# A change to a kernel

A Trainium2 kernel in raw Bass. Each change is traced through the code before it is run; then its result is given, and at the end why.

## The inputs

From the reference program:

~~~python
kernel_name = 'mk_gnn_preln_d1_gnn_r32_480b9d'
_drawn_inputs = setup_inputs
def setup_inputs(seed: int=0):
    np.random.seed(seed)
    _w = jnp.asarray
    def _rec_inputs():
        import jax
        import jax.numpy as jnp
        _gk = jax.random.key(seed)
        x = -0.000202 + 1 * jax.random.normal(jax.random.fold_in(_gk, 1), (50000, 128), jnp.float32)
        src = jax.random.randint(jax.random.fold_in(_gk, 2), (50000,), 0, 50000, jnp.int32)
        dst = jax.random.randint(jax.random.fold_in(_gk, 3), (50000,), 0, 50000, jnp.int32)
        _o = jnp.argsort(dst, stable=True)
        src = src[_o]
        dst = dst[_o]
        edge_type_32 = jax.random.randint(jax.random.fold_in(_gk, 12), (50000,), 0, 32, jnp.int32)
        edge_weight1 = jax.random.uniform(jax.random.fold_in(_gk, 13), (50000, 1), jnp.float32, 0.0, 0.999998)
        return (x, src, dst, edge_type_32, edge_weight1)
    x, src, dst, edge_type_32, edge_weight1 = _rec_inputs()
    def _L0_gnn_setup():
        import jax, jax.numpy as jnp
        import numpy as np
        N, E, D, F, R, B = (50000, 50000, 128, 128, 32, 8)
        key = jax.random.key(seed)
        ks = jax.random.split(key, 9)
        h = jax.random.normal(ks[0], (N, D), dtype=jnp.float32)
        src = jax.random.randint(ks[1], (E,), 0, N, dtype=jnp.int32)
        dst = jax.random.randint(ks[2], (E,), 0, N, dtype=jnp.int32)
        etype = jax.random.randint(ks[3], (E,), 0, R, dtype=jnp.int32)
        norm = jax.random.uniform(ks[4], (E, 1), dtype=jnp.float32)
        weight = jax.random.normal(ks[5], (B, D, F), dtype=jnp.float32) * (2.0 / (D + F)) ** 0.5
        w_comp = jax.random.normal(ks[6], (R, B), dtype=jnp.float32) * (2.0 / (R + B)) ** 0.5
        loop_weight = jax.random.normal(ks[7], (D, F), dtype=jnp.float32) * (2.0 / (D + F)) ** 0.5
        h_bias = jnp.zeros((F,), dtype=jnp.float32)
        return {'h': h, 'src': src, 'dst': dst, 'etype': etype, 'norm': norm, 'weight': weight, 'w_comp': w_comp, 'loop_weight': loop_weight, 'h_bias': h_bias}
    _L0_gnn_all = _L0_gnn_setup()
    _L0_gnn_in = {k: v for k, v in _L0_gnn_all.items() if k in ('weight', 'w_comp', 'loop_weight', 'h_bias')}
    del _L0_gnn_all
    return {'x': x, 'src': src, 'dst': dst, 'edge_type_32': edge_type_32, 'edge_weight1': edge_weight1, 'L0_gnn_weight': _L0_gnn_in['weight'], 'L0_gnn_w_comp': _L0_gnn_in['w_comp'], 'L0_gnn_loop_weight': _L0_gnn_in['loop_weight'], 'L0_gnn_h_bias': _L0_gnn_in['h_bias']}
def setup_inputs(seed=0):
    import zlib
    import numpy as np
    out = dict(_drawn_inputs(seed))
    spreads = {'L0_gnn_h_bias': (0.0, 0.1)}
    factors = {}
    for name, (base, spread) in spreads.items():
        noise = np.random.default_rng([zlib.crc32(name.encode()), seed]).standard_normal(out[name].shape)
        drawn = base * np.exp(spread * noise) if base else spread * noise
        out[name] = jnp.asarray(drawn.astype(out[name].dtype))
    for name, factor in factors.items():
        out[name] = (out[name] * factor).astype(out[name].dtype)
    return out
~~~

## The kernel

This version passes the check below. Parts that the changes do not touch are left out, as marked.

~~~python
from contextlib import ExitStack
import numpy as np
import concourse.bass as bass
from concourse import mybir
ALU = mybir.AluOpType
ACT = mybir.ActivationFunctionType
F32 = mybir.dt.float32
BF16 = mybir.dt.bfloat16
F16 = mybir.dt.float16
I32 = mybir.dt.int32
AX_X = mybir.AxisListType.X
P = 128
G = 4
RING = 3
TYPES = 7
EPS = 1e-5
HALVES = 2
FIRST = 8
DV = 2
NRING = 4
XRING = 8
SRING = 6
HRING = 2
HALF = P // 2
SEG_P = 104
AHEAD = 2
X_AT = 2
SEG_AT = 2
REL_AT = 6
STATS_AT = 2
STD_AT = 3
RELU_AT = 4
TURN_AT = 5
SUMS_AT = 6
OUT_AT = 5
MODE_STORE = 40
SPAN = 8
CROWD_STEP = 18
ROW_STEPS = 9
def sweep(eng, count, step, ring=RING, peel=5, first=0):
    for g in range(first, count):
        step(g, g // ring, g % ring)
def hold(eng, passed):
    eng.sem_inc(passed, 1)
def round_before(n, q, k=1, ring=RING):
    return n + (q - k) // ring
def round_after(n, q, ring=RING):
    return n + (q + 1) // ring
def beyond(g, n):
    return isinstance(g, int) and g >= n
def is_before(g, n):
    return isinstance(g, int) and g < n
def tiles_of(edges):
    return -(-edges // (P * G)) * G
def pad_node(nodes):
    return -(-nodes // P) * P
def build_layer(nc, x, src, dst_cols, dst, dst_next, type_rows, norm, dst_far, weight, mix_weight, loop_weight, bias, out):
    N, D = x.shape
    NT = src.shape[1]
    NG = NT // G
    EP = NT * P
    B = weight.shape[0]
    R = mix_weight.shape[0] // G
    F = loop_weight.shape[1]
    NW = -(-N // P)
    LAST = N - (NW - 1) * P
    NGW = -(-NW // G)
    SEG = SEG_P * HALVES
    FRONT = P
    BINS = NGW * G + SPAN
    STEPS = NGW + SUMS_AT
    DST_PAD = pad_node(N)
    NODES = FRONT + EP + P
    DUMMY = NODES + (NW + 1) * P
    ROWS = DUMMY + P
    C = F + 1
    assert D == P and F == P and R * G == P and 2 * G * P <= 1024 and B == 8
    assert SEG_P < FRONT and DST_PAD == NW * P and BINS <= 511 and NG > CROWD_STEP + ROW_STEPS and NGW == NG
    msgs = nc.dram_tensor("msgs", [ROWS, C], F32, kind="Internal").ap()
    mode = nc.dram_tensor("mode", [1, 1], I32, kind="Internal").ap()
    ctx = ExitStack()
    with ctx:
        def sb(name, shape, dt=F32):
            return ctx.enter_context(nc.sbuf_tensor(name, shape, dt))
        def psum(name, shape, dt=F32):
            return ctx.enter_context(nc.psum_tensor(name, shape, dt))
        def sem(name):
            return ctx.enter_context(nc.semaphore(name))
# ... lines 89 to 112 left out
        dst_far_i = sb("dst_far_i", [P, NT], I32)
        half_off = sb("half_off", [P, NGW * G, HALVES])
        crowded = sb("crowded", [P, 1])
        crowded16 = sb("crowded16", [P, 1], F16)
# ... lines 117 to 180 left out
        hT_ps = psum("hT_ps", [P, G, P])
        mix_ps = psum("mix_ps", [P, 512])
        def product(t, base):
            high = base >= B // 2
            return y_ps[(2 * t + (0 if high else 1)) % 5][:, base % (B // 2), :]
        s_iotas = sem("s_iotas")
        passed = {e: sem(f"passed_{e}") for e in ("sp", "pool", "act", "pe", "dve")}
# ... lines 188 to 268 left out
        n_h = sem("n_h")
        n_pick = sem("n_pick")
        n_rel = sem("n_rel")
        n_hT = sem("n_hT")
        n_hT_sb = sem("n_hT_sb")
        n_y = sem("n_y")
        n_res = sem("n_res")
        n_out = [sem(f"n_out{q}") for q in range(NRING)]
        X_WIN = x[0:(NW - 1) * P, :].rearrange("(w p) d -> p w d", p=P)
        OUT_WIN = out[0:(NW - 1) * P, :].rearrange("(w p) d -> p w d", p=P)
        LAST_FULL = NW - 1 - (NGW - 1) * G
        def node_group(g, at):
            return g - at if 0 <= g - at < NGW else None
        def windows_of(k):
            return G if k < NGW - 1 else LAST_FULL + 1
        def x_loads(k):
            return 1 if k < NGW - 1 else 1 + (LAST_FULL > 0)
        block = ctx.enter_context(nc.Block())
        @block.sync
        def _(sp):
            def load_types(c):
                if c >= 2:
                    sp.wait_ge(s_hot, (c - 1) * TYPES)
                groups = min(TYPES, NG - c * TYPES)
                for j in range(G):
                    sp.dma_start(type_bc[R * j:R * j + R, c % 2, 0:groups, :],
                                 type_rows[j:j + 1, c * TYPES:c * TYPES + groups, :].to_broadcast([R, groups, P])
                                 ).then_inc(s_types[c % 2], 16)
# ... lines 297 to 302 left out
            def store_messages(g, n, q):
                sp.wait_ge(s_msg, g * G + G)
                sp.wait_ge(s_dst_col, g + 1)
                sp.dma_start(msgs[FRONT + g * G * P:FRONT + (g + 1) * G * P, :].rearrange("(p t) c -> p (t c)", t=G),
                             msg[:, q, :, :].rearrange("p t c -> p (t c)")).then_inc(s_stored[q], 16)
                if g % TYPES == 0 and (g // TYPES + 1) * TYPES < NG:
                    load_types(g // TYPES + 1)
                if g == 1:
                    load_node_constants()
            def load_node_constants():
                sp.dma_start(w_loop[:, :], loop_weight).then_inc(s_loop, 16)
                sp.dma_start(seg[SEG_P:SEG_P + 1, :, :, :, 0:F].rearrange("p q j c f -> p (q j c) f"),
                             bias.rearrange("(a b f) -> a b f", a=1, b=1).to_broadcast([1, SRING * G * HALVES, F])
                             ).then_inc(s_loop, 16)
                sp.wait_ge(s_consts, 1)
                sp.dma_start(pick[SEG_P:SEG_P + 1, :, :, :, :].rearrange("p r j c n -> p (r j) (c n)"),
                             ones[SEG_P:SEG_P + 1, :].unsqueeze(1).to_broadcast([1, HRING * G, P])).then_inc(s_loop, 16)
                sp.wait_ge(s_front, 1)
                sp.dma_start(msgs[0:FRONT, :], cz[:, :]).then_inc(s_front_st, 16)
            def load_windows(k):
                windows, q = windows_of(k), k % SRING
                if k == 0:
                    sp.wait_ge(s_start, 1)
                    sp.wait_ge(s_front_st, 16)
                last = min(k + AHEAD, NG) - 1
                for g in range(max(0, last - RING + 1) if k == 0 or last == NG - 1 else last, last + 1):
                    sp.wait_ge(s_stored[g % RING], 16 * (g // RING + 1))
                if k >= SRING:
                    sp.wait_ge(n_y, k - SRING + 1)
                _, rows = nc.values_load_multi_w_load_instructions(
                    row_tab[0:1, bass.ds(k * G, windows)], (mybir.EngineType.SP,), min_val=0, max_val=ROWS - SEG,
                    skip_runtime_bounds_check_because="a window's row is clamped to the rows of the edges")
                for j, row in enumerate(rows):
                    sp.dma_start(seg[0:SEG_P, q, j, :, :],
                                 msgs[bass.ds(row, SEG), :].rearrange("(c p) f -> p c f", c=HALVES)
                                 ).then_inc(n_seg[q], 16)
            def store_results(k):
                r = k % NRING
                sp.wait_ge(n_res, k + 1)
                if k < NGW - 1:
                    sp.dma_start(OUT_WIN[:, k * G:(k + 1) * G, :], res[:, r, :, :]).then_inc(n_out[r], 16)
                else:
                    if LAST_FULL:
                        sp.dma_start(OUT_WIN[:, k * G:k * G + LAST_FULL, :], res[:, r, 0:LAST_FULL, :]).then_inc(n_out[r], 16)
                    sp.dma_start(out[(NW - 1) * P:N, :], res[0:LAST, r, LAST_FULL, :]).then_inc(n_out[r], 16)
            for g in range(NGW + OUT_AT):
                if node_group(g, SEG_AT) is not None:
                    load_windows(g - SEG_AT)
                if g < NG:
                    store_messages(g, g // RING, g % RING)
                if g == MODE_STORE:
                    sp.wait_ge(s_mode, 1)
                    sp.dma_start(mode, mode_i[:, :]).then_inc(s_table, 16)
                if node_group(g, OUT_AT) is not None:
                    store_results(g - OUT_AT)
            for r in range(NRING):
                sp.wait_ge(n_out[r], 16 * sum(x_loads(k) for k in range(r, NGW, NRING)))
            sp.wait_ge(s_table, 16)
            compact = sp.value_load(mode, min_val=0, max_val=1)
            with sp.If(compact > 0):
# ... lines 363 to 370 left out
                def load_again(g):
                    for j in range(G):
                        sp.dma_start(seg[0:SEG_P, 0, j, :, :],
                                     msgs[bass.ds(g * (G * P) + (NODES + j * P + HALF - SEG_P), SEG), :].rearrange(
                                         "(c p) f -> p c f", c=HALVES)).then_inc(f_load, 16)
                with sp.Fori(0, NGW - 1) as g:
                    load_again(g)
                    sp.dma_start(xw[:, 0, :, :], x[bass.ds(g * (G * P), G * P), :].rearrange("(j p) d -> p j d", p=P)
# ... lines 379 to 384 left out
                    hold(sp, passed["sp"])
                g = NGW - 1
                load_again(g)
                if LAST_FULL:
                    sp.dma_start(xw[:, 0, 0:LAST_FULL, :], X_WIN[:, g * G:g * G + LAST_FULL, :]).then_inc(f_load, 16)
                sp.dma_start(xw[0:LAST, 0, LAST_FULL, :], x[(NW - 1) * P:N, :]).then_inc(f_load, 16)
                sp.wait_ge(f_res, NGW)
                if LAST_FULL:
                    sp.dma_start(OUT_WIN[:, g * G:g * G + LAST_FULL, :], res[:, 0, 0:LAST_FULL, :]).then_inc(f_out, 16)
                sp.dma_start(out[(NW - 1) * P:N, :], res[0:LAST, 0, LAST_FULL, :]).then_inc(f_out, 16)
                sp.wait_ge(f_out, 16 * (NGW - 1 + x_loads(g)))
        @block.gpsimd
        def _(pool):
# ... lines 398 to 401 left out
            def add_pair(t, r):
                pool.wait_ge(s_z, t + 1)
                nc.gpsimd.tensor_tensor(u[:, r, :], z[:, r, 0, :], z[:, r, 1, :], ALU.add).then_inc(s_u, 1)
            def dst_column(g, n, q):
                if not is_before(g, RING):
                    pool.wait_ge(s_stored[q], n * 16)
                nc.gpsimd.tensor_copy(msg[:, q, :, F:C], dst_c[:, bass.ds(g * G, G)].unsqueeze(2)).then_inc(s_dst_col, 1)
            def gains(g, q):
                if is_before(g, 1):
                    pool.wait_ge(s_norm, 16)
                pool.wait_ge(s_rstd, g + 1)
                if not is_before(g, RING):
                    pool.wait_ge(s_mix, g - (RING - 1))
                nc.gpsimd.tensor_tensor(gain[:, q, :], norm_all[:, bass.ds(g * G, G)], rstd[:, q, :],
                                        ALU.mult).then_inc(s_gain, 1)
            def relative(k):
                r, q, windows = k % NRING, k % SRING, windows_of(k)
                pool.wait_ge(n_seg[q], k // SRING * (16 * G) + 16 * windows)
                if k >= NRING:
                    pool.wait_ge(n_pick, k - (NRING - 1))
                nc.gpsimd.tensor_tensor(rel[:, r, 0:windows, :], seg[0:SEG_P, q, 0:windows, :, F],
                                        half_off[0:SEG_P, k * G:k * G + windows, :],
                                        ALU.subtract).then_inc(n_rel, 1)
            def load_x(k):
                q = k % XRING
                if k >= XRING:
                    pool.wait_ge(n_res, k - XRING + 1)
                if k < NGW - 1:
                    pool.dma_start(xw[:, q, :, :], X_WIN[:, k * G:(k + 1) * G, :]).then_inc(n_x[q], 16)
                else:
                    if LAST_FULL:
                        pool.dma_start(xw[:, q, 0:LAST_FULL, :], X_WIN[:, k * G:k * G + LAST_FULL, :]).then_inc(n_x[q], 16)
                    pool.dma_start(xw[0:LAST, q, LAST_FULL, :], x[(NW - 1) * P:N, :]).then_inc(n_x[q], 16)
            def gathers(g, n, q):
# ... lines 436 to 446 left out
                for j in range(G):
                    if g == 2 and j == G - 1:
                        add_pair(0, 0)
                    if not beyond(g, NG):
                        nc.gpsimd.indirect_dma_start(
                            xg[:, q, j, :], None, x, bass.IndirectOffsetOnAxis(ap=idx[:, q, j:j + 1], axis=0)
                        ).then_inc(s_gather[q * G + j], 16)
                    if j == 2 and 3 <= g < NG + 2:
                        gains(g - 2, (q - 2) % RING)
                    if g == 3 and j < G - 1:
                        add_pair(j + 1, (j + 1) % RING)
                    if 4 <= g < NG + 3:
                        add_pair(g * G + (j - 3 * G), (q * G + j) % RING)
                if 2 <= g < NG + 2:
                    if is_before(g, 3):
                        pool.wait_ge(s_dst_c, 16)
                    dst_column(g - 2, round_before(n, q, 2), (q - 2) % RING)
                if node_group(g, X_AT) is not None:
                    load_x(g - X_AT)
                if node_group(g, REL_AT) is not None:
                    relative(g - REL_AT)
            sweep(pool, NGW + REL_AT, gathers)
            pool.wait_ge(s_table, 16)
            compact = pool.value_load(mode, min_val=0, max_val=1)
# ... lines 471 to 475 left out
                    nc.gpsimd.indirect_dma_start(
                        ccur[:, :], None, msgs, bass.IndirectOffsetOnAxis(ap=cidx[:, :], axis=0)).then_inc(c_cur, 16)
                    pool.wait_ge(c_new, t + 1)
                    hold(pool, passed["pool"])
                    nc.gpsimd.indirect_dma_start(
                        msgs, bass.IndirectOffsetOnAxis(ap=cidx[:, :], axis=0), ccur[:, :], None).then_inc(c_st, 16)
                    pool.wait_ge(c_st, t * 16 + 16)
        @block.scalar
        def _(act):
            def scale_bases(g, q, j):
                t, r = g * G + j, (q * G + j) % RING
                if j == 0:
                    act.wait_ge(s_mix, g + 1)
                if not is_before(g, 1) or j >= RING:
                    act.wait_ge(s_a, g * (2 * G) + 2 * (j - RING + 1))
                act.wait_ge(s_y_high, t + 1)
                nc.scalar.activation(z[:, r, 2, :], product(t, B // 2), ACT.Copy,
                                     scale=mix[:, q, j, B // 2:B // 2 + 1]).then_inc(s_z_high, 1)
                act.wait_ge(s_y, t + 1)
                for b in range(2):
                    ins = nc.scalar.activation(z[:, r, b, :], product(t, b), ACT.Copy, scale=mix[:, q, j, b:b + 1])
                ins.then_inc(s_z, 1)
            def group_means(g, n, q):
                if not is_before(g, RING):
                    act.wait_ge(s_hT, g - (RING - 1))
                    act.wait_ge(s_std, g - (RING - 1))
                    act.wait_ge(s_relu, g * G - (RING - 1) * G)
                for j in range(DV, G):
                    act.wait_ge(s_gather[q * G + j], n * 16 + 16)
                    nc.scalar.activation(h[:, q, j, :], xg[:, q, j, :], ACT.Copy, scale=-1.0 / D,
                                         accum_out=neg_mean[:, q, j:j + 1]).then_inc(s_mean_act, 1)
            def group_squares(g, q):
                for j in range(DV, G):
                    act.wait_ge(s_mean_act, g * (G - DV) + (j - DV + 1))
                    nc.scalar.activation(h[:, q, j, :], xg[:, q, j, :], ACT.Square, bias=neg_mean[:, q, j:j + 1],
                                         accum_out=squares[:, q, j - DV:j - DV + 1]).then_inc(s_squares, 1)
            def window_std(k):
                r = k % NRING
                act.wait_ge(n_mv, k + 1)
                if k >= NRING:
                    act.wait_ge(n_rstd, k - (NRING - 1))
                nc.scalar.activation(nstd[:, r, :], nmv[:, r, :, 1], ACT.Sqrt, bias=eps_col[:, 0:1]).then_inc(n_std, 1)
            def window_relu(k, j):
                r, q, v = k % NRING, k % XRING, k % HRING
                if j == 0:
                    act.wait_ge(n_shift, k + 1)
                    if k >= HRING:
                        act.wait_ge(n_hT, k - (HRING - 1))
                ins = nc.scalar.activation(hw[:, v, j, :], xw[:, q, j, :], ACT.Relu, bias=shift[:, r, j:j + 1],
                                           scale=nrstd[:, r, j:j + 1])
                if j == windows_of(k) - 1:
                    ins.then_inc(n_h, 1)
            def window_hT(k):
                act.wait_ge(n_hT, k + 1)
                if k >= HRING:
                    act.wait_ge(n_y, k - (HRING - 1))
                nc.scalar.activation(hwT[:, k % HRING, :, :], hT_ps[:, :, :], ACT.Copy).then_inc(n_hT_sb, 1)
            def step(g, n, q):
                here = g < NG
                def mixing(j):
                    if 1 <= g <= NG:
                        scale_bases(g - 1, (q - 1) % RING, j)
                def normalised(tiles):
                    for j in tiles:
                        nc.scalar.activation(h[:, q, j, :], xg[:, q, j, :], ACT.Relu,
                                             bias=neg_mean[:, q, j:j + 1]).then_inc(s_relu, 1)
                def window(j):
                    k = node_group(g, RELU_AT)
                    if k is not None and j < windows_of(k):
                        window_relu(k, j)
                mixing(0)
                if here:
                    act.wait_ge(s_mean, g + 1)
                    act.wait_ge(s_squares, (g + 1) * (G - DV))
                    if not is_before(g, RING):
                        act.wait_ge(s_hT, g - (RING - 1))
                    normalised(range(0, G // 2))
                    if not is_before(g, RING):
                        act.wait_ge(s_rstd, g - (RING - 1))
                    nc.scalar.activation(std[:, q, 0:DV], mv[:, q, :, 1], ACT.Sqrt, bias=eps_col[:, 0:1])
                    nc.scalar.activation(std[:, q, DV:G], squares[:, q, :], ACT.Sqrt, bias=eps_col[:, 0:1],
                                         scale=1.0 / D).then_inc(s_std, 1)
                if node_group(g, STD_AT) is not None:
                    window_std(g - STD_AT)
                window(0)
                mixing(1)
                if here:
                    normalised(range(G // 2, G))
                if node_group(g, TURN_AT) is not None:
                    window_hT(g - TURN_AT)
                window(1)
                mixing(2)
                if here:
                    act.wait_ge(s_hT, g + 1)
                    if not is_before(g, RING):
                        act.wait_ge(s_y, g * G - (RING - 1) * G)
                    nc.scalar.activation(hT[:, q, :, :], hT_ps[:, :, :], ACT.Copy).then_inc(s_hT_sb, 1)
                window(2)
                if not beyond(g, NG - 1):
                    group_means(g + 1, round_after(n, q), (q + 1) % RING)
                mixing(3)
                if not beyond(g, NG - 1):
                    group_squares(g + 1, (q + 1) % RING)
                window(3)
            act.dma_start(dst_i[:, :], dst).then_inc(s_dst, 16)
            act.dma_start(next_i[:, :], dst_next).then_inc(s_dst, 16)
            act.dma_start(w_mix[:, :], mix_weight).then_inc(s_weights, 16)
            act.dma_start(w_all[:, :, :], weight.rearrange("b d f -> d b f")).then_inc(s_weights, 16)
            act.wait_ge(s_consts, 1)
            nc.scalar.activation(root[:, :], eps_col[:, :], ACT.Sqrt)
            act.wait_ge(s_limits, 1)
            for k in range(SPAN):
                nc.scalar.activation(signs[:, k, :], dst_f[:, :], ACT.Sign, bias=limits[:, k:k + 1], scale=-1.0,
                                     accum_out=below_sum[:, k:k + 1]).then_inc(s_below, 1)
            group_means(0, 0, 0)
            group_squares(0, 0)
            sweep(act, STEPS, step)
            act.wait_ge(s_table, 16)
            compact = act.value_load(mode, min_val=0, max_val=1)
            with act.If(compact > 0):
                with act.Fori(0, NGW) as g:
                    act.wait_ge(f_mv, g + 1)
                    hold(act, passed["act"])
                    nc.scalar.activation(nstd[:, 0, :], nmv[:, 0, :, 1], ACT.Sqrt, bias=eps_col[:, 0:1]).then_inc(f_std, 1)
                    act.wait_ge(f_shift, g + 1)
                    hold(act, passed["act"])
                    for j in range(G):
                        ins = nc.scalar.activation(hw[:, 0, j, :], xw[:, 0, j, :], ACT.Relu, bias=shift[:, 0, j:j + 1],
                                                   scale=nrstd[:, 0, j:j + 1])
                    ins.then_inc(f_h, 1)
                    act.wait_ge(f_hT, g + 1)
                    hold(act, passed["act"])
                    nc.scalar.activation(hwT[:, 0, :, :], hT_ps[:, :, :], ACT.Copy).then_inc(f_hT_sb, 1)
        @block.tensor
        def _(pe):
            def count_bins(half):
                counts = win_ps[0:1, :, :].rearrange("p b f -> p (b f)")
                pe.wait_ge(s_bins, half + 1)
                for k in range(half * (SPAN // 2), (half + 1) * (SPAN // 2)):
                    nc.tensor.matmul(counts[:, 0:BINS], ones16[:, :], bin_count[:, k, :],
                                     start=k == 0, stop=k == SPAN - 1)
                if half == 1:
                    nc.tensor.matmul(counts[:, BINS:BINS + 1], ones16[:, :], bad16[:, :],
                                     start=True, stop=True).then_inc(s_hist, 1)
            pe.wait_ge(s_weights, 16 * 2)
            def products(g, q, j):
                t = g * G + j
                if t >= 3:
                    pe.wait_ge(s_a, 2 * (t - 2))
                nc.tensor.matmul(y_ps[2 * t % 5][:, :, :], hT[:, q, j, :], w_all[:, B // 2:B, :],
                                 start=True, stop=True).then_inc(s_y_high, 1)
                if t >= 2:
                    pe.wait_ge(s_b, 3 * (t - 1))
                nc.tensor.matmul(y_ps[(2 * t + 1) % 5][:, :, :], hT[:, q, j, :], w_all[:, 0:B // 2, :],
                                 start=True, stop=True).then_inc(s_y, 1)
            def window_transposes(k):
                pe.wait_ge(n_h, k + 1)
                for j in range(windows_of(k)):
                    mm = nc.tensor.transpose(hT_ps[:, j, :], hw[:, k % HRING, j, :], ident[:, :])
                mm.then_inc(n_hT, 1)
            def sums(v, q, windows):
                for j in range(windows):
                    nc.tensor.matmul(win_ps[:, j, :], hwT[:, v, j, :], w_loop[:, :], start=j == 0, stop=False)
                for j in range(windows):
                    for c in range(HALVES):
                        mm = nc.tensor.matmul(win_ps[:, j, :][c * HALF:(c + 1) * HALF],
                                              pick[:, v, j, c, :][0:SEG_P + 1], seg[0:SEG_P + 1, q, j, c, 0:F],
                                              start=False, stop=j == windows - 1)
                return mm
            def window_sums(k):
                if k == 0:
                    pe.wait_ge(s_loop, 16 * 3)
                    pe.wait_ge(s_meta, 1)
                pe.wait_ge(n_hT_sb, k + 1)
                pe.wait_ge(n_pick, k + 1)
                if k > 0:
                    pe.wait_ge(n_res, k)
                sums(k % HRING, k % SRING, windows_of(k)).then_inc(n_y, 1)
            def step(g, n, q):
                def messages(j):
                    if 1 <= g <= NG:
                        if j == 0:
                            pe.wait_ge(s_hT_sb, g)
                        products(g - 1, (q - 1) % RING, j)
                messages(0)
                messages(1)
                if node_group(g, TURN_AT) is not None:
                    window_transposes(g - TURN_AT)
                if node_group(g, SUMS_AT) is not None:
                    window_sums(g - SUMS_AT)
                messages(2)
                if g < NG:
                    pe.wait_ge(s_hot, g + 1)
                    if not is_before(g, 1):
                        pe.wait_ge(s_mix, g)
                    if g == CROWD_STEP:
                        pe.wait_ge(s_crowded, 1)
                        nc.tensor.matmul(mix_ps[0:1, 0:1], ones16[:, :], crowded16[:, :], start=True, stop=True)
                    nc.tensor.matmul(mix_ps[:, P:P + G * B], hotT[:, q, :], w_mix[:, :],
                                     start=True, stop=True).then_inc(s_mix_ps, 1)
                    if is_before(g, 1):
                        count_bins(0)
                    pe.wait_ge(s_relu, g * G + G)
                    if node_group(g, TURN_AT) is not None:
                        pe.wait_ge(n_hT_sb, g - TURN_AT + 1)
                    for j in range(G):
                        mm = nc.tensor.transpose(hT_ps[:, j, :], h[:, q, j, :], ident[:, :])
                    mm.then_inc(s_hT, 1)
                messages(3)
            step(0, 0, 0)
            count_bins(1)
            sweep(pe, STEPS, step, first=1)
            pe.wait_ge(s_table, 16)
            compact = pe.value_load(mode, min_val=0, max_val=1)
            with pe.If(compact > 0):
                pe.wait_ge(n_hT_sb, NGW)
                pe.wait_ge(s_mix, NG)
                pe.wait_ge(n_res, NGW)
                with pe.Fori(0, NT) as t:
                    pe.wait_ge(c_dst, t + 1)
                    nc.tensor.transpose(hT_ps[:, 0, :], cdst[:, :], ident[:, :]).then_inc(c_row, 1)
                    pe.wait_ge(c_step, t * 7 + 1)
                    nc.tensor.matmul(mix_ps[:, 0:F], ceq[:, :], cm[:, 0:F], start=True, stop=True).then_inc(c_sum, 1)
                with pe.Fori(0, NGW) as g:
                    pe.wait_ge(f_h, g + 1)
                    hold(pe, passed["pe"])
                    for j in range(G):
                        mm = nc.tensor.transpose(hT_ps[:, j, :], hw[:, 0, j, :], ident[:, :])
                    mm.then_inc(f_hT, 1)
                    pe.wait_ge(f_hT_sb, g + 1)
                    hold(pe, passed["pe"])
                    pe.wait_ge(f_pick, g + 1)
                    hold(pe, passed["pe"])
                    sums(0, 0, G).then_inc(f_y, 1)
        @block.vector
        def _(dve):
            nc.vector.memset(ones[:, :], 1.0)
            nc.vector.memset(eps_col[:, :], EPS).then_inc(s_consts, 1)
            nc.vector.memset(ones16[:, :], 1.0)
            nc.vector.memset(ones_row[:, :], 1.0)
            dve.wait_ge(s_iotas, 3)
            nc.vector.tensor_copy(iota_n[:, :], iota_i[:, :])
            nc.vector.tensor_copy(part_f[:, :], part_i[:, :])
# ... lines 719 to 740 left out
            def check_order():
                nc.vector.tensor_tensor(falls[:, 0:NT - 1], dst_f[:, 0:NT - 1], dst_f[:, 1:NT], ALU.is_gt)
                nc.vector.tensor_tensor(falls[:, NT - 1:NT], dst_f[:, NT - 1:NT], next_f[:, :],
                                        ALU.is_gt).then_inc(s_step, 1)
                dve.wait_ge(s_step, 7)
                nc.vector.tensor_reduce(bad[:, 0:1], falls[:, :], AX_X, ALU.max).then_inc(s_step, 1)
            def bin_counts(half):
                lo, hi = half * (SPAN // 2), (half + 1) * (SPAN // 2)
                dve.wait_ge(s_below, hi)
                if half == 0:
                    nc.vector.tensor_scalar(in_bin[:, 0:1], below_sum[:, 0:1], 0.5, NT / 2, ALU.mult, ALU.add)
                else:
                    nc.vector.tensor_scalar(bad[:, 1:2], below_sum[:, SPAN - 1:SPAN], NT - 0.5, None,
                                            ALU.is_lt).then_inc(s_step, 1)
# ... lines 755 to 767 left out
            def copy_hist():
                dve.wait_ge(s_hist, 1)
                nc.vector.tensor_copy(hist[:, :], win_ps[0:1, :, :].rearrange("p b f -> p (b f)")[
                    :, 0:BINS + 1]).then_inc(s_meta, 1)
            def row_step(k):
                if k == 0:
                    dve.wait_ge(s_meta, 1)
                    nc.vector.tensor_tensor_scan(upto[:, :], ones_row[:, :], hist[:, 0:BINS], 0.0, ALU.mult,
                                                 ALU.add).then_inc(s_step, 1)
                    nc.vector.tensor_scalar(cap[:, :], win_off[0:1, :], float(G * P * AHEAD - SEG_P - (G - 1) * P), None,
                                            ALU.add).then_inc(s_step, 1)
                    nc.vector.memset(cz[:, 0:F], 0.0)
                    nc.vector.memset(cz[:, F:C], -1.0).then_inc(s_front, 1)
                elif k == 1:
                    dve.wait_ge(s_step, 11)
                    nc.vector.tensor_tensor(start_c[:, :], upto[:, :], cap[:, :], ALU.min).then_inc(s_step, 1)
                    nc.vector.tensor_copy(half_off[:, :, 0], win_off[:, 0:NGW * G])
                    nc.vector.tensor_scalar(half_off[:, :, 1], win_off[:, 0:NGW * G], float(HALF), None, ALU.add)
                elif k == 2:
                    dve.wait_ge(s_step, 12)
# ... lines 788 to 802 left out
                elif k == 7:
                    dve.wait_ge(s_step, 16)
                    nc.vector.tensor_copy(crowded16[:, :], crowded[:, :]).then_inc(s_crowded, 1)
                    nc.vector.tensor_tensor(late[:, :], upto[:, 0:BINS], cap[:, :], ALU.is_gt).then_inc(s_step, 1)
                else:
                    dve.wait_ge(s_step, 17)
                    nc.vector.tensor_reduce(mode_f[:, 3:4], late[:, 0:NW], AX_X, ALU.max).then_inc(s_step, 1)
            def choose_mode():
                dve.wait_ge(s_crowded_sum, 1)
                dve.wait_ge(s_step, 18)
                nc.vector.tensor_tensor(mode_f[:, 1:2], mode_f[:, 0:1], hist[:, BINS:BINS + 1], ALU.add).then_inc(s_step, 1)
                dve.wait_ge(s_step, 19)
                nc.vector.tensor_tensor(mode_f[:, 2:3], mode_f[:, 1:2], mode_f[:, 3:4], ALU.add).then_inc(s_step, 1)
                dve.wait_ge(s_step, 20)
                nc.vector.tensor_scalar(mode_f[:, 1:2], mode_f[:, 2:3], 0.5, None, ALU.is_gt).then_inc(s_step, 1)
                dve.wait_ge(s_step, 21)
                nc.vector.tensor_copy(mode_i[:, :], mode_f[:, 1:2]).then_inc(s_mode, 1)
            def add(acc, t, c, base, first):
                return nc.vector.scalar_tensor_tensor(out=acc, in0=product(t, base), scalar=c[:, base:base + 1],
                                                      in1=first, op0=ALU.mult, op1=ALU.add)
            def sum_high(g, q, j, base):
                r, before = (q * G + j) % RING, g * (3 * G) + 3 * j + (base - 5)
                if base == 5:
                    dve.wait_ge(s_z_high, g * G + j + 1)
                    first = z[:, r, 2, :]
                    if not is_before(g, 1) or j >= RING:
                        dve.wait_ge(s_msg, g * G + j - (RING - 1))
                else:
                    dve.wait_ge(s_b, before)
                    first = sum_b[:, r, :]
                add(sum_b[:, r, :], g * G + j, mix[:, q, j, :], base, first).then_inc(s_b, 1)
            def sum_low(g, q, j, base):
                r, before = (q * G + j) % RING, g * (2 * G) + 2 * j + (base - 2)
                if base == 2:
                    dve.wait_ge(s_u, g * G + j + 1)
                    first = u[:, r, :]
                else:
                    dve.wait_ge(s_b, g * (3 * G) + 3 * j + 3)
                    dve.wait_ge(s_a, before)
                    first = sum_a[:, r, :]
                add(sum_a[:, r, :], g * G + j, mix[:, q, j, :], base, first).then_inc(s_a, 1)
            def message(g, n, q, j):
                r = (q * G + j) % RING
                if j == 0 and not is_before(g, RING):
                    dve.wait_ge(s_stored[q], n * 16)
                dve.wait_ge(s_a, g * (2 * G) + 2 * j + 2)
                nc.vector.tensor_tensor(msg[:, q, j, 0:F], sum_a[:, r, :], sum_b[:, r, :], ALU.add).then_inc(s_msg, 1)
            def tile_slot(g, n, q, j, more):
                now = not is_before(g, 1) and not beyond(g, NG + 1)
                p = g - 1, round_before(n, q), (q - 1) % RING
                b = p if j else (g - 2, round_before(n, q, 2), (q - 2) % RING)
                bj = (j - 1) % G
                past = (1 if j else 2) <= g <= (NG if j else NG + 1)
                an, aq = round_after(n, q), (q + 1) % RING
                if now:
                    sum_high(p[0], p[2], j, 5)
                if past:
                    sum_low(b[0], b[2], bj, 2)
                if now:
                    sum_high(p[0], p[2], j, 6)
                if past:
                    sum_low(b[0], b[2], bj, 3)
                if more:
                    dve.wait_ge(s_gather[aq * G + j], an * 16 + 16)
                    if j == 0 and not is_before(g, RING - 1):
                        dve.wait_ge(s_bn, g * (2 * DV) - (RING - 2) * (2 * DV))
                        dve.wait_ge(s_std, g - (RING - 2))
                        dve.wait_ge(s_relu, g * G - (RING - 2) * G)
                    nc.vector.bn_stats(stats[:, aq, j, :], xg[:, aq, j, :]).then_inc(s_bn, 1)
                if now:
                    sum_high(p[0], p[2], j, 7)
                if more:
                    dve.wait_ge(s_bn, g * (2 * DV) + (2 * DV + 2 * j + 1))
                if past:
                    message(*b, bj)
                if more:
                    nc.vector.bn_aggr(mv[:, aq, j, :], stats[:, aq, j, :]).then_inc(s_bn, 1)
            def one_hot(g, q):
                if not is_before(g, RING):
                    dve.wait_ge(s_mix_ps, g - (RING - 1))
                if g % TYPES == 0:
                    dve.wait_ge(s_types[g // TYPES % 2], 16 * G * (g // TYPES // 2 + 1))
                nc.vector.tensor_scalar(hotT[:, q, :], type_bc[:, g // TYPES % 2, g % TYPES, :], kind_f[:, 0:1], None,
                                        ALU.is_equal).then_inc(s_hot, 1)
            def means(g, q):
                dve.wait_ge(s_bn, g * (2 * DV) + 2 * DV)
                nc.vector.tensor_scalar(neg_mean[:, q, 0:DV], mv[:, q, :, 0], -1.0, None, ALU.mult).then_inc(s_mean, 1)
            def window_stats(k, j):
                if j == 0:
                    dve.wait_ge(n_x[k % XRING], 16 * (k // XRING + x_loads(k)))
                nc.vector.bn_stats(nstats[:, k % NRING, j, :], xw[:, k % XRING, j, :]).then_inc(n_bn, 1)
            def window_means(k):
                r = k % NRING
                dve.wait_ge(n_bn, k * G + windows_of(k))
                for j in range(windows_of(k)):
                    ins = nc.vector.bn_aggr(nmv[:, r, j, :], nstats[:, r, j, :])
                ins.then_inc(n_mv, 1)
            def window_rstd(k):
                r = k % NRING
                dve.wait_ge(n_std, k + 1)
                nc.vector.reciprocal(nrstd[:, r, :], nstd[:, r, :]).then_inc(n_rstd, 1)
            def window_shift(k):
                r = k % NRING
                dve.wait_ge(n_rstd, k + 1)
                nc.vector.scalar_tensor_tensor(out=shift[:, r, :], in0=nmv[:, r, :, 0], scalar=-1.0,
                                               in1=nrstd[:, r, :], op0=ALU.mult, op1=ALU.mult).then_inc(n_shift, 1)
            def one_hot_rows(v, r, windows):
                shape = [SEG_P, windows * HALVES, HALF]
                return nc.vector.tensor_tensor(
                    pick[0:SEG_P, v, 0:windows, :, :].rearrange("p j c n -> p (j c) n"),
                    iota_n[0:SEG_P, 0:HALF].unsqueeze(1).to_broadcast(shape),
                    rel[:, r, 0:windows, :].rearrange("p j c -> p (j c)").unsqueeze(2).to_broadcast(shape),
                    ALU.is_equal)
            def window_rows(k):
                if k >= HRING:
                    dve.wait_ge(n_y, k - (HRING - 1))
                dve.wait_ge(n_rel, k + 1)
                one_hot_rows(k % HRING, k % NRING, windows_of(k)).then_inc(n_pick, 1)
            def results(r, q, windows):
                return nc.vector.scalar_tensor_tensor(out=res[:, r, 0:windows, :], in0=win_ps[:, 0:windows, :], scalar=0.0,
                                                      in1=xw[:, q, 0:windows, :], op0=ALU.max, op1=ALU.add)
            def window_results(k):
                r = k % NRING
                dve.wait_ge(n_y, k + 1)
                if k >= NRING:
                    dve.wait_ge(n_out[r], 16 * (k // NRING))
                results(r, k % XRING, windows_of(k)).then_inc(n_res, 1)
            def step(g, n, q):
                more, here = not beyond(g, NG - 1), not beyond(g, NG)
                def stats_of(j):
                    k = node_group(g, STATS_AT)
                    if k is not None and j < windows_of(k):
                        window_stats(k, j)
                tile_slot(g, n, q, 0, more)
                stats_of(0)
                tile_slot(g, n, q, 1, more)
                stats_of(1)
                if here:
                    dve.wait_ge(s_std, g + 1)
                    if not is_before(g, RING):
                        dve.wait_ge(s_gain, g - (RING - 1))
                    nc.vector.reciprocal(rstd[:, q, :], std[:, q, :]).then_inc(s_rstd, 1)
                if more:
                    means(g + 1, (q + 1) % RING)
                if node_group(g, TURN_AT) is not None:
                    window_rows(g - TURN_AT)
                if node_group(g, SUMS_AT) is not None:
                    window_results(g - SUMS_AT)
                tile_slot(g, n, q, 2, False)
                stats_of(2)
                if here:
                    dve.wait_ge(s_gain, g + 1)
                    dve.wait_ge(s_mix_ps, g + 1)
                    if g == CROWD_STEP:
                        nc.vector.tensor_copy(mode_f[:, 0:1], mix_ps[0:1, 0:1]).then_inc(s_crowded_sum, 1)
                    nc.vector.tensor_tensor(mix[:, q, :, :],
                                            mix_ps[:, P:P + G * B].rearrange("p (t b) -> p t b", t=G),
                                            gain[:, q, :].unsqueeze(2).to_broadcast([P, G, B]),
                                            ALU.mult).then_inc(s_mix, 1)
                if node_group(g, STD_AT) is not None:
                    window_rstd(g - STD_AT)
                tile_slot(g, n, q, 3, False)
                stats_of(3)
                if more:
                    one_hot(g + 1, (q + 1) % RING)
                if node_group(g, STD_AT) is not None:
                    window_shift(g - STD_AT)
                if node_group(g, STATS_AT) is not None:
                    window_means(g - STATS_AT)
                if 0 < g <= ROW_STEPS:
                    row_step(g - 1)
                if g == CROWD_STEP + 1:
                    choose_mode()
            bin_limits()
            check_order()
            bin_counts(0)
            for j in range(DV):
                dve.wait_ge(s_gather[j], 16)
                nc.vector.bn_stats(stats[:, 0, j, :], xg[:, 0, j, :]).then_inc(s_bn, 1)
                dve.wait_ge(s_bn, 2 * j + 1)
                nc.vector.bn_aggr(mv[:, 0, j, :], stats[:, 0, j, :]).then_inc(s_bn, 1)
            one_hot(0, 0)
            means(0, 0)
            bin_counts(1)
            step(0, 0, 0)
            copy_hist()
            sweep(dve, STEPS, step, first=1)
            dve.wait_ge(s_table, 16)
            compact = dve.value_load(mode, min_val=0, max_val=1)
            def again(g, loads):
                dve.wait_ge(f_load, loads)
                hold(dve, passed["dve"])
                for j in range(G):
                    ins = nc.vector.bn_stats(nstats[:, 0, j, :], xw[:, 0, j, :])
                ins.then_inc(f_dve, 1)
                dve.wait_ge(f_dve, g * 4 + 2)
                hold(dve, passed["dve"])
                for j in range(G):
                    ins = nc.vector.bn_aggr(nmv[:, 0, j, :], nstats[:, 0, j, :])
                ins.then_inc(f_mv, 1)
                nc.vector.tensor_tensor(rel[:, 0, :, :], seg[0:SEG_P, 0, :, :, F], coff[0:SEG_P, :, :],
                                        ALU.subtract).then_inc(f_dve, 1)
                dve.wait_ge(f_dve, g * 4 + 3)
                hold(dve, passed["dve"])
                nc.vector.tensor_scalar(coff[:, :, :], coff[:, :, :], float(G * P), None, ALU.add).then_inc(f_dve, 1)
                one_hot_rows(0, 0, G).then_inc(f_pick, 1)
                dve.wait_ge(f_std, g + 1)
                hold(dve, passed["dve"])
                nc.vector.reciprocal(nrstd[:, 0, :], nstd[:, 0, :]).then_inc(f_dve, 1)
                dve.wait_ge(f_dve, g * 4 + 5)
                hold(dve, passed["dve"])
                nc.vector.scalar_tensor_tensor(out=shift[:, 0, :], in0=nmv[:, 0, :, 0], scalar=-1.0,
                                               in1=nrstd[:, 0, :], op0=ALU.mult, op1=ALU.mult).then_inc(f_shift, 1)
                dve.wait_ge(f_y, g + 1)
                hold(dve, passed["dve"])
                results(0, 0, G).then_inc(f_res, 1)
            with dve.If(compact > 0):
                dve.wait_ge(s_front_st, 16)
                nc.vector.tensor_scalar(cz[:, F:C], part_f[:, :], -2.0 * P, None, ALU.add).then_inc(c_own, 1)
                with dve.Fori(0, NW + 3) as w:
                    dve.wait_ge(c_own, w + 1)
                    nc.vector.tensor_scalar(cz[:, F:C], cz[:, F:C], float(P), None, ALU.add).then_inc(c_own, 1)
                    dve.wait_ge(c_own, w + 2)
                    nc.vector.tensor_copy(cc[:, 7:8], cz[:, F:C]).then_inc(c_zero, 1)
                    dve.wait_ge(c_zero_st, w * 16 + 16)
                    hold(dve, passed["dve"])
                with dve.Fori(0, NT) as t:
                    tile_dst = cm[:, F:C]
                    dve.wait_ge(c_load, t * 16 + 16)
                    nc.vector.tensor_scalar(cdst[:, :], ones[:, :], tile_dst, None, ALU.mult).then_inc(c_dst, 1)
                    dve.wait_ge(c_row, t + 1)
                    nc.vector.tensor_scalar(ceq[:, :], hT_ps[:, 0, :], tile_dst, None, ALU.is_equal).then_inc(c_step, 1)
                    nc.vector.tensor_scalar(cc[:, 1:2], tile_dst, N - 0.5, None, ALU.is_gt).then_inc(c_step, 1)
                    nc.vector.scalar_tensor_tensor(out=cc[:, 3:4], in0=part_f[:, :], scalar=float(DUMMY - NODES),
# ... lines 1037 to 1052 left out
                nc.vector.tensor_copy(coff[:, :, :], half_off[:, 0:G, :]).then_inc(f_dve, 1)
                with dve.Fori(0, NGW - 1) as g:
                    again(g, g * (16 * (G + 1)) + 16 * (G + 1))
                again(NGW - 1, (NGW - 1) * (16 * (G + 1)) + 16 * (G + x_loads(NGW - 1)))
def kernel(**inputs):
    import concourse.bacc as bacc
# ... lines 1059 to 1061 left out
    def give(name, a):
        arrays[name] = np.ascontiguousarray(a)
        args.append(nc.dram_tensor(name, arrays[name].shape, mybir.dt.from_np(arrays[name].dtype),
                                   kind="ExternalInput").ap())
    N = inputs["x"].shape[0]
    tiles = tiles_of(inputs["src"].shape[0])
    def edge_row(name, pad):
        a = inputs[name].reshape(-1)
        rows = np.full((P * tiles,), pad, a.dtype)
        rows[0:a.shape[0]] = a
        return rows
    def group_cols(name, pad):
        return edge_row(name, pad).reshape(tiles // G, P, G).transpose(1, 0, 2).reshape(P, tiles)
# ... lines 1075 to 1080 left out
    R, B = w_comp.shape
# ... lines 1082 to 1096 left out
    args.append(nc.dram_tensor("out", inputs["x"].shape, F32, kind="ExternalOutput").ap())
# ... lines 1098 to 1101 left out
~~~

## The check

Each version is built for the chip and then run in the instruction-level simulator with its race detector on. The run must end, and the outputs must be finite and agree with the reference within bounds. A version can fail by a data race, a semaphore race, a deadlock, NaN or inf, wrong values, a read of memory that it has not written, or a refusal by the build. The simulator fills memory that was never written with NaN and refuses most reads of bytes that still belong to an earlier tile.

## Change 1, to the kernel above

~~~diff
--- before.py
+++ after.py
@@ -558,25 +558,33 @@
                 if node_group(g, STD_AT) is not None:
                     window_std(g - STD_AT)
                 window(0)
+                if not here:
+                    window(1)
                 mixing(1)
                 if here:
                     normalised(range(G // 2, G))
+                else:
+                    window(2)
+                    window(3)
                 if node_group(g, TURN_AT) is not None:
                     window_hT(g - TURN_AT)
-                window(1)
+                if here:
+                    window(1)
                 mixing(2)
                 if here:
                     act.wait_ge(s_hT, g + 1)
                     if not is_before(g, RING):
                         act.wait_ge(s_y, g * G - (RING - 1) * G)
                     nc.scalar.activation(hT[:, q, :, :], hT_ps[:, :, :], ACT.Copy).then_inc(s_hT_sb, 1)
-                window(2)
+                if here:
+                    window(2)
                 if not beyond(g, NG - 1):
                     group_means(g + 1, round_after(n, q), (q + 1) % RING)
                 mixing(3)
                 if not beyond(g, NG - 1):
                     group_squares(g + 1, (q + 1) % RING)
-                window(3)
+                if here:
+                    window(3)
             act.dma_start(dst_i[:, :], dst).then_inc(s_dst, 16)
             act.dma_start(next_i[:, :], dst_next).then_inc(s_dst, 16)
             act.dma_start(w_mix[:, :], mix_weight).then_inc(s_weights, 16)
@@ -944,10 +952,13 @@
                     nc.vector.reciprocal(rstd[:, q, :], std[:, q, :]).then_inc(s_rstd, 1)
                 if more:
                     means(g + 1, (q + 1) % RING)
-                if node_group(g, TURN_AT) is not None:
+                late_rows = g - TURN_AT >= NGW - AHEAD
+                if node_group(g, TURN_AT) is not None and not late_rows:
                     window_rows(g - TURN_AT)
                 if node_group(g, SUMS_AT) is not None:
                     window_results(g - SUMS_AT)
+                if node_group(g, TURN_AT) is not None and late_rows:
+                    window_rows(g - TURN_AT)
                 tile_slot(g, n, q, 2, False)
                 stats_of(2)
                 if here:
~~~

### Trace

1. The diff, hunk by hunk.
   - ACT `step`, `g >= NG`: `window(1)` moves ahead of `mixing(1)`. `window(2)` and `window(3)` move ahead of `window_hT(g - TURN_AT)`. Touched are `hw`, `hwT`, PSUM `hT_ps`, and semaphores `n_h`, `n_hT`, `n_hT_sb`.
   - ACT `step`, `g < NG`: the same calls under `if here`, in the old places.
   - DVE `step`: for `g - TURN_AT >= NGW - AHEAD`, `window_rows` moves behind `window_results`. Touched are `pick`, `n_pick`, `n_y`, `n_res`, `res`, `win_ps`.

2. Sizes. N = 50000 gives NW = 391, LAST = 80, NGW = 98. NT = 392, so NG = 98, and STEPS = 104. LAST_FULL = 390 - 388 = 2, so `windows_of(97)` = 3 and all others are 4. The new ACT order holds for g = 98..103. It has relu work at g = 98..101 (k = 94..97) and `window_hT` work at g = 98..102 (k = 93..97). `late_rows` matters at g = 101 and 102 (k = 96, 97).

3. Are the relu inputs still ready? `window_relu(k, 0)` takes `act.wait_ge(n_shift, k + 1)` and `act.wait_ge(n_hT, k - (HRING - 1))`, and `window(0)` still comes first. At g = 98, k = 94: n_shift >= 95 comes from DVE g = 97, and n_hTt >= 93 is not a separate name but `n_hT` >= 93, from PE g = 97. Windows 1 to 3 use the same slots, `hw[:, 0]` and `shift[:, 94 % 4]`. For k = 97 the increment sits on j = 2 and `window(3)` is skipped. Nothing is lost or doubled.

4. Can the ACT order deadlock? At g = 98 `window_hT(93)` needs n_hT >= 94. PE issues `window_transposes(93)` at g = 98 after `messages(1)`, with n_h >= 94 from ACT g = 97. Its `messages(0)` and `messages(1)` need sums fed by ACT's earlier mixing calls, and `mixing(1)` still precedes `window_hT`. No added window waits on anything past that point. No cycle.

5. DVE swap, g = 101. `window_results(95)` waits n_y >= 96. PE `window_sums(95)` needs n_hT_sb >= 96 (ACT g = 100), n_pick >= 96 (`window_rows(95)`, DVE g = 100) and n_res >= 95 (DVE g = 100). PE runs `window_transposes(96)` first, needing n_h >= 97 from ACT g = 100. All are reachable. Then `window_rows(96)` gives n_pick = 97, which PE wants only at g = 102.

6. DVE swap, g = 102. `window_results(96)` waits n_y >= 97; PE `window_sums(96)` has n_pick 97, n_res 96, and n_hT_sb 97 from ACT g = 101. `window_rows(97)` follows and yields 98 for g = 103. For `pick[:, 1]` the wait n_y >= 96 covers the reads of group 95. The swap closes.

7. Who protects `hT_ps`? It is [P, 4, 128] fp32, 2048 bytes, one bank. `window_transposes(k)` writes it after only `pe.wait_ge(n_h, k + 1)`. Must the ACT read in `window_hT(k - 1)` be finished by then? For g < NG, PE also takes `pe.wait_ge(n_hT_sb, g - TURN_AT + 1)` before the transposes of `h`, and the next step's `messages(0)` waits `s_hT_sb` >= g + 1. So through g = 98 the bank is free: `s_hT_sb` >= 98 and n_h >= 94 both stand.

8. From g = 99 those waits are gone, since `messages` is empty and `g < NG` is false. Before the change, n_h = k + 1 was raised by a window issued after `window_hT(k - 1)` in the same ACT step: for k = 94 by `window(3)`, for k = 97 by `window(2)`. The Trainium skill's PSUM page says the ScalarE queue is strict FIFO, and that updates attached to engine instructions fire on completion. So n_h carried the end of the bank's read.

9. After the change, ACT g = 98 is: windows 0 to 3 of k = 94, the last raising n_h to 95, then `window_hT(93)` reading `hT_ps`. PE g = 99 waits n_h >= 95 and writes `hT_ps[:, j, :]`. Is another wait in between enough?
   - `window_sums(92)`, PE g = 98: n_hT_sb >= 93 means `window_hT(92)` is done, not 93.
   - `messages(2)` and `messages(3)`, PE g = 98: the last is t = 391, with s_a >= 778 (tiles to 388) and s_b >= 1170 (tiles to 389). Tile 389's `s_z_high` comes from `mixing(1)`, ahead of `window_hT(93)`.
   - `window_sums(93)` waits n_hT_sb >= 94, but follows `window_transposes(94)` on PE.
   - ACT's own n_hT >= 94 orders it behind the write of 93 only.
   None orders the read of 93 before the write of 94.

10. Middle and last trips. g = 100: n_h >= 96 is raised by the last relu of k = 95, directly ahead of `window_hT(94)`; PE has confirmed only n_hT_sb >= 94. Once n_h reaches 96, PE's four transposes and ACT's copy can run together. g = 101: n_h 97 against `window_hT(95)`, with 95 confirmed. g = 102: n_h 98 from j = 2 against `window_hT(96)`, with 96 confirmed. Four unordered pairs in all.

11. Consequence. A TensorE write and a ScalarE read meet in the same bank and all quadrants. The Trainium skill's PSUM page says this raises PSUM_COLLISION without arbitration. `hwT` could also take group 94's data in place of 93's, but the missing order is met first.

12. The omitted parts (in `gathers` and others) are not guessed at; the printed PE and ACT bodies decide this bank. The DVE swap and the semaphore counts close. The fault on `hT_ps` exists on every schedule as an absent ordering, first for the pair `window_hT(93)` and `window_transposes(94)`. The forecast is a data race on that PSUM bank, ahead of any wrong values.

Verdict before the run: it fails with a data race (chance of passing: 4 in 100).

### Result

The version failed with a data race.

~~~text
PsumBankConflict: PSUM bank conflict (core 0): PE WRITE(hT_ps) and the earlier Activation READ(hT_ps) both use PSUM bank 6, partitions 0-31, and nothing orders them: the earlier instruction is Activation instruction #2831 and engine PE is only synchronized with Activation instructions through #2830.
Prior Instruction I-13051 : ACT Activation wait:S[n_y]>=92 out=[dt.float32@hwT_set+512:[[1024, 128], [1, 512]]] in=[dt.float32@hT_ps_set:[[512, 128], [1, 512]], 0, 1, 0] func=ActivationFunctionType.Copy  update:S[n_hT_sb]++1
Current Instruction I-17553 :  PE Matmult wait:S[n_h]>=95 out=[dt.float32@hT_ps_set:[[512, 128], [1, 128]]] in=[dt.float32@ident_set:[[128, 128], [1, 128]], dt.float32@hw_set:[[1024, 128], [1, 128]]] start_tensor_calc=True stop_tensor_calc=True is_transpose=True tile_size=(128, 128) tile_position=(0, 0) 
~~~

## Trying a fix

Step 9 already found this fault. Activation #2831, with `S[n_y]>=92`, is the bank-6 read in `window_hT(93)`; the PE transpose with `S[n_h]>=95` is `window_transposes(94)`, ordered only through #2830, the last relu. PE must confirm `n_hT_sb` >= k before writing.

~~~diff
--- before.py
+++ after.py
@@ -639,4 +639,6 @@
             def window_transposes(k):
                 pe.wait_ge(n_h, k + 1)
+                if k > 0:
+                    pe.wait_ge(n_hT_sb, k)
                 for j in range(windows_of(k)):
                     mm = nc.tensor.transpose(hT_ps[:, j, :], hw[:, k % HRING, j, :], ident[:, :])
~~~

The count k marks completion of `window_hT(k - 1)`, so all four pairs of step 10 are ordered. Through g = 98 the same count was already reached one step earlier. At g = 99, `window_hT(93)` needs only `n_hT` >= 94 and `n_y` >= 92, both from earlier PE steps; later trips shift alike, so no cycle appears. The increment to k + 1 follows the new transposes. The remaining risk is a second fault in the reordered tail or left-out lines. Chance of passing: 93 in 100.

The patched version passed the check.

The pass confirms that with `pe.wait_ge(n_hT_sb, k)` the check finds no race and no deadlock in the reordered tail; the patched version was not run on a chip. The patch cures the fault. Up to k = 93 the count was already awaited one step earlier, so new order falls only on k = 94 to 97, where PE's transposes now wait for the end of ACT's copy. Both moves of the change stay.

## Why change 1 failed

The deciding rule is in the Trainium skill's PSUM page: two engines on one bank and quadrant need an order between them. In the passing kernel `window_hT(g - TURN_AT)` stood before `window(1)` to `window(3)`, so the increment of `n_h` carried the end of the copy. A run on a chip can meet the fault (not run): that page says overlap raises PSUM_COLLISION and colliding reads return wrong data.

The trace in hindsight. The forecast was right. Steps 8 and 9 decided it, and both hold. The three later pairs of step 10 follow from the same code, but the message reports only the first. The patched version still has the ACT reordering and the DVE swap, so its pass agrees with steps 4 to 6 for this check, and the new wait covers all four pairs. The mixed-up `hwT` data in step 11 was not shown by any run.

To carry over. When work that raises a semaphore is moved ahead of another access on the same in-order queue, check whether another engine's wait on that semaphore was also what ordered its next conflicting access, to the same bytes or the same PSUM bank and quadrant, behind that one, especially in tail iterations where other waits have dropped out.
